# A change to a kernel

A Trainium2 kernel in raw Bass. Each change is traced through the code before it is run; then its result is given, and at the end why.

## The inputs

The reference program's inputs, by name, type and shape:

~~~text
x: float32 [4, 128, 128]
ctx_1024: float32 [4, 2048, 128]
mask_BxS2_if0: int32 [4, 2048]
mask_1x1xSxS2_ik0: int32 [1, 1, 128, 2048]
L0_xattn_Wk: float32 [128, 128]
L0_xattn_bk: float32 [128]
L0_xattn_Wv: float32 [128, 128]
L0_xattn_bv: float32 [128]
L0_xattn_Wq: float32 [128, 128]
L0_xattn_bq: float32 [128]
L0_xattn_Woff: float32 [80, 128]
L0_xattn_boff: float32 [80]
L0_xattn_Wo: float32 [128, 128]
L0_xattn_bo: float32 [128]
L0_attn_Wq: float32 [128, 128]
L0_attn_Wk: float32 [128, 128]
L0_attn_Wv: float32 [128, 128]
L0_attn_Wo: float32 [128, 128]
L0_attn_gn_weight: float32 [128]
L0_attn_gn_bias: float32 [128]
L0_ffn_Wg: float32 [8, 128]
L0_ffn_W1: float32 [8, 512, 128]
L0_ffn_b1: float32 [8, 512]
L0_ffn_Wo: float32 [128, 256]
L0_ffn_bo: float32 [128]
L1_xattn_Wq: float32 [128, 128]
L1_xattn_bq: float32 [128]
L1_xattn_Wk: float32 [128, 128]
L1_xattn_bk: float32 [128]
L1_xattn_Wv: float32 [128, 128]
L1_xattn_bv: float32 [128]
L1_xattn_Wo: float32 [128, 128]
L1_xattn_bo: float32 [128]
L1_attn_attention_mask: bool [2, 256]
L1_attn_ln1_w: float32 [128]
L1_attn_ln1_b: float32 [128]
L1_attn_ln2_w: float32 [128]
L1_attn_ln2_b: float32 [128]
L1_attn_conv_w: float32 [128, 2]
L1_attn_Wq: float32 [128, 64]
L1_attn_Wk: float32 [128, 64]
L1_attn_Wv: float32 [128, 128]
L1_attn_Wg: float32 [128, 128]
L1_attn_Wout: float32 [128, 128]
L1_attn_router_w: float32 [16, 8, 2]
L1_attn_w1: float32 [128, 352]
L1_attn_w3: float32 [128, 352]
L1_attn_w2: float32 [352, 128]
L1_ffn_router_w: float32 [8, 128]
L1_ffn_w1: float32 [8, 128, 512]
L1_ffn_w2: float32 [8, 512, 128]
~~~

## The kernel

This version passes the check below. Parts that the changes do not touch are left out, as marked.

~~~python
from contextlib import ExitStack
import concourse.bass as bass
import numpy as np
from concourse import mybir
F32 = mybir.dt.float32
BF16 = mybir.dt.bfloat16
I32 = mybir.dt.int32
ALU = mybir.AluOpType
ACT = mybir.ActivationFunctionType
AX = mybir.AxisListType
P = 128
B = 4
D = 128
S2 = 2048
H = 16
HD = D // H
NK = 5
E1 = H * NK
QL = 32
NE = 8
HID0 = 256
HID1 = 512
FF = 352
# ... lines 24 to 28 left out
TOK = B * P
# ... lines 30 to 33 left out
WARM = 13
LN_A, LN_B, LN_C, LN_D, LN_E, LN_E2, LN_F = range(7)
PAIR = (0, 1, 3, 6)
def bf16_bits(a):
    return (np.ascontiguousarray(a).view(np.uint32) >> 16).astype(np.uint16)
def constants():
# ... lines 40 to 57 left out
    mid = np.where(rr[:, None] < 60, 64 * hf[:, None] + jq // QL * QL + 14.96, odd)
# ... lines 59 to 82 left out
    t[1, ..., 0, :] = -np.sin(fr)[:, None, None, :]
# ... lines 84 to 89 stand in the diff
_at = 0
for _n, _w in (("bkv", 256), ("bq", D), ("bo", D), ("x_bo", D), ("ff_bo", D), ("x_bv", D), ("rw", 2 * D)):
    ROWS[_n] = slice(_at, _at + _w)
    _at += _w
NROWS = _at
EARLY = ROWS["x_bo"].stop
ROPE1 = slice(0, 1024)
BEFORE = slice(1024, 1088)
WE_R, WE_G, WE_O, WE_FF = 256, 288, 416, 544
COLS = {n: i for i, n in enumerate(
    ["bq", "gn_w", "gn_b", "x_bq", "x_bk", "eps", "ln1_w", "ln1_b", "conv0", "conv1", "ln2_w", "ln2_b"])}
B1COL = len(COLS)
NCOLS = B1COL + NE * 4
# ... lines 103 to 137 left out
    cols = [f("L0_xattn_bq"), f("L0_attn_gn_weight"), f("L0_attn_gn_bias"), f("L1_xattn_bq"), f("L1_xattn_bk"),
            np.full(D, EPS, np.float32), f("L1_attn_ln1_w"), f("L1_attn_ln1_b"), cw[0], cw[1],
            f("L1_attn_ln2_w"), f("L1_attn_ln2_b")]
# ... lines 141 to 143 left out
STAGES = "ABCDEF"
def program(nc, t, out):
    ctx = ExitStack()
    with ctx:
        def sb(name, shape, dt=F32):
            return ctx.enter_context(nc.sbuf_tensor(name, shape, dt))
        def sem(name):
            return ctx.enter_context(nc.semaphore(name))
# ... lines 152 to 154 left out
        FAI = sb("FAI", [1, 1], I32)
        FDI = sb("FDI", [1, 1], I32)
# ... lines 157 to 160 left out
        X = sb("X", [P, B, D])
        XH = sb("XH", [P, B, D])
# ... lines 163 to 168 left out
        ident = sb("ident", [P, P])
        rows = sb("rows_sb", [P, NROWS])
        bias_row = sb("bias_row", [1, EARLY])
        crows = sb("crows_sb", [P, 1088])
        cols = sb("cols_sb", [P, NCOLS])
        head = sb("head_sb", [P, 4])
        row = lambda n: rows[:, ROWS[n]]
        col = lambda n: cols[:, COLS[n]:COLS[n] + 1]
# ... lines 177 to 180 left out
        w_c = sb("w_c_sb", [P, 8 + 2 * D])
        w_d = sb("w_d_sb", [P, 4 * D])
        w_e = sb("w_e_sb", [P, WE_FF + 2 * FF])
        w_e2 = sb("w_e2_sb", [P, 3, D])
        w_f = sb("w_f_sb", [P, 8])
        def room(tile, width):
            at = [0]
            def take(shape):
                n = int(np.prod(shape[1:]))
                v = tile[:, at[0]:at[0] + n]
                at[0] += n
                assert at[0] <= width
                names = "abcd"[:len(shape) - 1]
                return v.rearrange(f"p ({' '.join(names)}) -> p {' '.join(names)}", **dict(zip(names, shape[1:])))
            return take
        SCR = sb("SCR", [P, 5120])
# ... lines 197 to 202 left out
        loc, mid, pick = place[:, 7:71], place[:, 71:135], place[:, 135:155]
        QpT = before_b([P, TOK])
        Qq = before_b([P, 2, H, 2, HD])
        Y = before_b([P, 4, 256])
# ... lines 207 to 210 left out
        R = sb("R", [P, 4, 256], BF16)
        SELR = sb("SELR", [P, 2048])
# ... lines 213 to 215 left out
        after_sel = room(SELR, 2048)
# ... lines 217 to 222 left out
        DEV = first([P, 4, 256])
# ... lines 224 to 241 left out
        GM = gd([P, S2])
        GMI = GM.bitcast(I32)
# ... lines 244 to 248 left out
        PT = later([P, 2, H, P])
        keep = room(KEEP, 5120)
        after = room(KEEP, 5120)
        w_c1 = later([P, NE * 2 * HID0])
        after_c = room(w_c1, 4096)
        after_a = room(SCR, 5120)
        GT = later([P, 2, 4, TOK])
        w_f1 = later([P, NE * HID1])
        w_f2 = later([P, NE * 4 * D])
# ... lines 258 to 264 left out
        GVS = VSF.rearrange("p (b h k d) -> p b h k d", b=B, h=H, k=NK)
# ... lines 266 to 276 left out
        T0 = after([P, B, P])
# ... lines 278 to 280 left out
        RS = after([P, P])
        OM = after([P, 4, P])
        in_scr = room(SCR, 5120)
        QB = in_scr([P, 2, H, P])
        QM, VZ = QB[:, 0].rearrange("p (j b) t -> p j (b t)", j=4), QB[:, 1].rearrange("p h t -> p (h t)").rearrange("p (i n) -> p i n", i=16)
        def own(v):
            ap = v.rearrange("p i (j r) -> p i j r", j=4)[:, :, :, 0:HD]
            step = [list(d) for d in ap.ap]
            step[2][0] += HD
            return bass.AP(tensor=ap.tensor, offset=ap.offset, ap=step)
        PR = sb("PR", [P, B, NE])
        EX = sb("EX", [P, B, NE])
        CMP = after_sel([P, B, NE, NE])
        CMQ = after_sel([P, B, NE, NE])
# ... lines 295 to 300 stand in the diff
        MB = sb("MB", [P, P], BF16)
        identh = sb("identh", [P, P], BF16)
        ONEH = sb("ONEH", [P, 1, P])
        kTd = sb("kTd", [P, B, P])
        vd = sb("vd", [P, B, P])
# ... lines 306 to 309 left out
        VMD = after([P, 16, P])
# ... lines 311 to 316 left out
        QK = after_a([P, B, 2, 64])
        QR = after_a([P, B, 2, 64])
# ... lines 319 to 326 stand in the diff
        SMM = after_a([P, 10, H])
        DT = after_a([P, 10, H])
        OO = after_c([P, B, D])
        OQ = after_c([P, B, D])
        HF = room(decay[:, :, :].rearrange("p h t -> p (h t)"), 2048)([P, 3, TOK])
        BK = ctx.enter_context(nc.psum_tensor("BK", [P, 8, 512], F32))
        bank = lambda i: BK[:, i, :]
        loads = {n: sem("in_" + n) for n in (
            "x", "ident", "rows", "crows", "cols", "w_q", "w_a", "win", "tail", "pos", "sel", "w_b", "w_c",
            "w_c1", "w_d", "w_e", "w_f1", "w_f2", "decay", "flags")}
# ... lines 337 to 339 left out
        ln_var, ln_rstd, ln_xhat = sem("ln_var"), sem("ln_rstd"), sem("ln_xhat")
        ln_xT_ps, ln_xT = sem("ln_xT_ps"), sem("ln_xT")
        consts_ready = sem("consts_ready")
        kvw_ps, kvw_ready = sem("kvw_ps"), sem("kvw_ready")
        kd_ps, kd_ready, vd_ready = sem("kd_ps"), sem("kd_ready"), sem("vd_ready")
        a_q_ps, a_qT, a_qq, a_off_ps, a_y, a_r = (sem("a_" + n) for n in ("q_ps", "qT", "qq", "off_ps", "y", "r"))
# ... lines 346 to 392 stand in the diff
        def sample_bank(n):
# ... lines 394 to 397 left out
        def vcopy(act, v):
            act.wait_ge(a_prod, v + 1)
            act.activation(VS[:, v // 4, v % 4].rearrange("p n d k -> p n d k"),
                           transposed_unit()[:, :, :, HD:2 * HD].rearrange("p k n d -> p n d k"), ACT.Copy).then_inc(a_vs, 1)
        sbank = lambda t: bank((0, 1, 2, 7)[t % 4])
        off_at = lambda g: bank((5, 6, 6, 4)[g])[:, g // 2 % 2 * 256:g // 2 % 2 * 256 + 256]
# ... lines 404 to 409 stand in the diff
        before_f = PAIRS
        @block.sync
        def _(sp):
            def load(dst, src, s):
                sp.dma_start(dst, src).then_inc(loads[s], 16)
# ... lines 415 to 424 left out
            load(head16[:, :], t["c_head16"], "flags")
            load(mtail[:, :], t["mask_q"][:, S2 - P:S2], "flags")
# ... lines 427 to 437 stand in the diff
                        sp.dma_start(GCH, t["ctxT"][:, bass.ds(b, 1), bass.ds(c * P, P)].rearrange("p b n -> p (b n)"))\
                          .then_inc(ga_in, 16)
                sp.wait_ge(ga_ctx, 1)
            sp.wait_ge(a_ctx, 4)
            load(w_c1, t["w_c1"], "w_c1")
            load(w_f1, t["w_f1"], "w_f1")
# ... lines 444 to 452 stand in the diff
                        sp.dma_start(GC, t["ctxT"][:, bass.ds(b, 1), bass.ds(c * P, P)].rearrange("p b n -> p (b n)"))\
                          .then_inc(gd_in, 16)
# ... lines 455 to 458 left out
        def _(pool):
            chain = [0]
            def settle(ins):
                chain[0] += 1
                ins.then_inc(pool_chain, 1)
                pool.wait_ge(pool_chain, chain[0])
# ... lines 465 to 469 left out
            def power(n):
                for h in range(2):
# ... lines 472 to 495 stand in the diff
                    pool.wait_ge(l_vex, 1)
# ... lines 497 to 512 left out
        def _(act):
            chain = [0]
            def settle(ins):
                chain[0] += 1
                ins.then_inc(act_chain, 1)
                act.wait_ge(act_chain, chain[0])
            def load(dst, src, s):
                act.dma_start(dst, src).then_inc(loads[s], 16)
# ... lines 521 to 548 left out
            for s in STAGES:
                if s == "A":
# ... lines 551 to 588 left out
                    evac(7, 0)
# ... lines 590 to 596 stand in the diff
                        act.wait_ge(ga_once, 2)
                        act.activation(SCOF, SCOF, ACT.Exp).then_inc(ga_exp, 1)
                    ctx_T("A", (3, 4))
                if s == "B":
# ... lines 601 to 615 left out
                    for b in range(B):
# ... lines 617 to 631 stand in the diff
                                    act.wait_ge(e_g, p - 3)
                                o = B1COL + 4 * e + 2 + p % 2
                                act.activation(SG[:, e % 2, p % 2, :], hbank(2 * p + 1), ACT.Sigmoid, bias=cols[:, o:o + 1])\
# ... lines 635 to 641 stand in the diff
                if s == "D":
# ... lines 643 to 664 left out
                    for b in range(B):
# ... lines 666 to 672 stand in the diff
                            with act.Fori(0, S2 // P) as c:
                                it = b * (S2 // P) + c
# ... lines 675 to 684 left out
                if s == "E":
# ... lines 686 to 696 left out
                    act.activation(LGE[:, :, :, :], LGT[:, :, :, :], ACT.Exp).then_inc(l_le, 1)
                    act.wait_ge(l_oc, 1)
# ... lines 699 to 705 stand in the diff
                    for j, (o, w) in enumerate(FFT):
                        act.wait_ge(l_ff_ps, 2 * j + 1)
                        act.activation(HF[0:w, j, :], BK[0:w, j, :], ACT.Silu).then_inc(l_ffs, 1)
        @block.vector
        def _(dve):
            chain = [0]
            def settle(ins):
                chain[0] += 1
                ins.then_inc(dve_chain, 1)
                dve.wait_ge(dve_chain, chain[0])
# ... lines 716 to 752 left out
            def mixing_weights():
                w, c0, c1 = (cols[:, COLS[n]:COLS[n] + 1] for n in ("ln1_w", "conv0", "conv1"))
                wb = cols[:, COLS["ln1_w"]:COLS["ln1_w"] + 2]
                dve.tensor_scalar(MIX[:, 0:2], wb, c1, None, ALU.mult)
                settle(dve.tensor_scalar(MIX[:, 2:4], wb, c0, None, ALU.mult))
                dve.tensor_tensor(MIX[:, 3:4], MIX[:, 3:4], MIX[:, 1:2], ALU.add)
# ... lines 759 to 773 stand in the diff
                shape[axis] = n
                return v.to_broadcast(shape)
# ... lines 776 to 790 left out
            def tail_values():
                dve.wait_ge(kd_ps, 2)
                dve.wait_ge(loads["crows"], 48)
                dve.tensor_tensor(vd[:, :, :], bank(6).rearrange("p (b n) -> p b n", b=B), over(row("x_bv"), B),
# ... lines 795 to 801 stand in the diff
# ... lines 802 to 821 left out
                    def queries():
                        dve.wait_ge(a_q_ps, 2)
                        for a in range(2):
                            ins = dve.tensor_copy(
                                Qq[:, a].rearrange("p h f d -> p f h d"),
# ... lines 827 to 835 stand in the diff
                        settle(dve.tensor_reduce(FLA[:, 0:1], MKB[:, :, :], AX.XY, ALU.max, apply_absolute_value=True))
# ... lines 837 to 883 left out
                    for u in range(STEPS):
# ... lines 885 to 898 left out
                        if u == 23:
# ... lines 900 to 906 stand in the diff
# ... lines 907 to 919 left out
# ... lines 920 to 926 stand in the diff
# ... lines 927 to 1012 left out
                if s == "B":
# ... lines 1014 to 1028 left out
                    for b in range(B):
# ... lines 1030 to 1034 left out
                                              decay[:, 4 * g:4 * g + 4, :], ALU.mult).then_inc(b_pt, 1)
# ... lines 1036 to 1042 stand in the diff
                    dve.tensor_scalar(CTT[:, :], T1[:, :, :].rearrange("p b t -> p (b t)"), col("gn_b"), None, ALU.add)\
                       .then_inc(b_on, 1)
                    residual("B", X)
                if s in "CF":
                    k = FFNS.index(s)
# ... lines 1048 to 1053 stand in the diff
                    dve.tensor_tensor(EX[:, :, :], lg, over(S1[:, :], NE, 2), ALU.subtract).then_inc(r_z, 1)
# ... lines 1055 to 1058 left out
                    other, own = over(PR[:, :, :], NE, 2), over(PR[:, :, :], NE, 3)
# ... lines 1060 to 1069 left out
                    settle(dve.tensor_reduce(S1[:, :], PR[:, :, :], AX.X, ALU.add))
# ... lines 1071 to 1114 stand in the diff
                    stats(LN_D, X, of_stage(s))
# ... lines 1116 to 1140 left out
                    for b in range(B):
# ... lines 1142 to 1150 left out
                        if b:
# ... lines 1152 to 1162 stand in the diff
                        dve.wait_ge(gd_m0, 2)
                        with dve.Fori(0, B) as b:
                            with dve.Fori(0, S2 // P) as c:
                                it = b * (S2 // P) + c
# ... lines 1167 to 1186 left out
                                                  None, ALU.mult).then_inc(gd_o, 1)
# ... lines 1188 to 1194 stand in the diff
                    dve.wait_ge(ln_xT_ps, xT_count(LN_E))
# ... lines 1196 to 1251 left out
                    dve.tensor_tensor(hv(OO), hv(OO), over(m2, HD, 2), ALU.subtract).then_inc(l_oc, 1)
                    dve.wait_ge(l_sq, 1)
# ... lines 1254 to 1260 stand in the diff
                        pair = slice(2 * h, 2 * h + 2)
                        dve.wait_ge(proj_ps, 2 * PROJ.index("E") + 1 + h)
# ... lines 1263 to 1275 left out
        def _(pe):
# ... lines 1277 to 1285 left out
            def stay_warm(bk, n=WARM):
                for _ in range(n):
                    pe.matmul(BK[:, bk, 0:P], ident[:, :], ident[:, :], start=True, stop=True)
# ... lines 1289 to 1316 left out
            for s in STAGES:
                if s == "A":
# ... lines 1319 to 1379 left out
                    def back(v):
# ... lines 1381 to 1387 left out
                        if v == 5:
# ... lines 1389 to 1395 stand in the diff
                    pe.wait_ge(a_sel, 1)
# ... lines 1397 to 1412 left out
                    def turned(h):
                        pe.wait_ge(a_ctx, 2 * h + 2)
# ... lines 1415 to 1421 stand in the diff
                        for b in range(B):
# ... lines 1423 to 1518 left out
                if s in "CF":
# ... lines 1520 to 1522 left out
                    norm_T(ln, 7)
# ... lines 1524 to 1538 stand in the diff
                                    pe.wait_ge(e_g, u // 2 - 2)
                                o = (4 * e + j // 2 + 2 * (j % 2)) * P
                            else:
                                if u >= 6:
                                    pe.wait_ge(e_act, before_f + u - 5)
                                o = u * P
                            ins = pe.matmul(hbank(u), w1[:, o:o + P], XT[:, :], start=True, stop=True)
# ... lines 1546 to 1580 stand in the diff
                                pe.wait_ge(d_exp, 4 * (b - 1) + g + 1)
# ... lines 1582 to 1613 left out
                    for b in range(B):
                        turn(b, (0, 1))
                        if b + 1 < B:
# ... lines 1617 to 1630 stand in the diff
                                pe.matmul(BK[:, 0, 0:P], w_d[:, 0:D], GC, start=True, stop=True)
                                pe.matmul(BK[:, 1, 0:P], GC, w_d[:, D:2 * D], start=True, stop=True).then_inc(gd_kv_ps, 1)
                            with pe.Fori(0, H) as h:
                                it = b * H + h
# ... lines 1635 to 1701 left out
~~~

## The check

Each version is built for the chip and then run in the instruction-level simulator with its race detector on. The run must end, and the outputs must be finite and agree with the reference within bounds. A version can fail by a data race, a semaphore race, a deadlock, NaN or inf, wrong values, a read of memory that it has not written, or a refusal by the build. The simulator fills memory that was never written with NaN and refuses most reads of bytes that still belong to an earlier tile.

## Change 1, to the kernel above

~~~diff
--- before.py
+++ after.py
@@ -84,6 +84,9 @@
     t[1, ..., 1, :] = np.sin(fr)[:, None, None, :]
     t[:, :, 0] *= hdk ** -0.5
     tri = np.arange(NE)[:, None] > np.arange(NE)[None, :]
+    r = np.arange(96)
+    c["c_gate"] = bf16_bits((r[:, None] % 32 == np.arange(NE)[None, :]).astype(np.float32))
+    c["c_rests"] = np.stack([-1.0 * (r >= 32), -1.0 * (r >= 64)], 1).astype(np.float32)
     c["c_rows"] = np.concatenate([t.reshape(-1), tri.reshape(-1)]).astype(np.float32)[None]
     return c
 ROWS = {}
@@ -295,6 +298,14 @@
         RK = sb("RK", [P, B, NE])
         S1 = sb("S1", [P, B])
         CW = sb("CW", [P, B, NE])
+        CW3 = R[:, :, :].rearrange("p g n -> p (g n)").bitcast(F32)[:, 0:B * 96].rearrange("p (b t e) -> p b t e", b=B, t=3)
+        gate = sb("gate", [96, NE], BF16)
+        rests = sb("rests", [96, 2])
+        CWB = after_sel([P, TOK])[0:96]
+        CW_HI, CW_MD = CWB.bitcast(BF16)[:, 0:TOK], CWB.bitcast(BF16)[:, TOK:2 * TOK]
+        CWR = after_sel([P, TOK])[0:96]
+        CWS = after_sel([P, TOK // 2])[0:96].bitcast(BF16)
+        SUM = room(PT.rearrange("p a h t -> p (a h t)"), 4096)([P, 2, TOK])
         SG = room(KVW[:, :, :, :, :].rearrange("p i h f n -> p (i h f n)"), 4096)([P, 2, 2, TOK])
         PO = SG.rearrange("p a j n -> p (a j n)")[:, 0:10 * D].rearrange("p (i n) -> p i n", i=10)
         mtail = sb("mtail", [P, P], I32)
@@ -319,8 +330,8 @@
         Q2 = after_a([P, B, 2, 64])
         VV = after_c([P, B, D])
         GS = after_c([P, B, D])
-        LGT = sb("LGT", [P, 2, B, H])
-        LGE = sb("LGE", [P, 2, B, H])
+        LGT = after_a([P, 2, B, H])
+        LGE = after_a([P, 2, B, H])
         PDT = after_a([P, 10, 64])
         NS = after_a([P, B, H])
         OH = after_a([P, B, H])
@@ -346,47 +357,47 @@
         a_sel = sem("a_sel")
         a_ix_ps, a_abs, a_w = sem("a_ix_ps"), sem("a_abs"), sem("a_w")
         a_samp_ps, a_sk, a_tr_ps, a_prod, a_vs = (sem("a_" + n) for n in ("samp_ps", "sk", "tr_ps", "prod", "vs"))
-        a_z, a_exp, a_dev, a_sco, a_soft, a_mix, a_ctx = (sem("a_" + n) for n in ("z", "exp", "dev", "sco", "soft", "mix", "ctx"))
+        a_z, a_exp, a_sco, a_soft, a_mix, a_ctx = (sem("a_" + n) for n in ("z", "exp", "sco", "soft", "mix", "ctx"))
         ctx_ready, ctxT_ps, ctxT_ready, proj_ps = (sem(n) for n in ("ctx_ready", "ctxT_ps", "ctxT_ready", "proj_ps"))
         xb_ready, x_ready = sem("xb_ready"), sem("x_ready")
         b_qk_ps, b_v_ps, b_rot, b_v = (sem("b_" + n) for n in ("qk_ps", "v_ps", "rot", "v"))
         b_blk, b_s_ps, b_pt, b_o_ps, b_oT = (
             sem("b_" + n) for n in ("blk", "s_ps", "pt", "o_ps", "oT"))
-        b_sq, b_var_ps, b_std, b_rs, b_wide_ps, b_on = (sem("b_" + n) for n in ("sq", "var_ps", "std", "rs", "wide_ps", "on"))
+        b_sq, b_var_ps, b_rs, b_wide_ps, b_on = (sem("b_" + n) for n in ("sq", "var_ps", "rs", "wide_ps", "on"))
+        std_ready = sem("std_ready")
         r_lg_ps, r_z, r_exp, r_cw = (sem("r_" + n) for n in ("lg_ps", "z", "exp", "cw"))
         e_h_ps, e_act, e_g, e_y_ps, e_sum = (sem("e_" + n) for n in ("h_ps", "act", "g", "y_ps", "sum"))
+        c_split, c_wide_ps, c_part, c_sum = (sem("c_" + n) for n in ("split", "wide_ps", "part", "sum"))
         d_mb, d_q_ps, d_q, d_blk, d_s_ps, d_mx, d_mn, d_exp = (
             sem("d_" + n) for n in ("mb", "q_ps", "q", "blk", "s_ps", "mx", "mn", "exp"))
         d_pT_ps, d_pT, d_pT2, d_o_ps, d_om = (sem("d_" + n) for n in ("pT_ps", "pT", "pT2", "o_ps", "om"))
         l_hc, l_vex, l_mix, l_qkv_ps, l_qkv, l_rot, l_rstdx = (
             sem("l_" + n) for n in ("hc", "vex", "mix", "qkv_ps", "qkv", "rot", "rstdx"))
-        l_ld, l_le, l_oc, l_sq, l_vs, l_std, l_ff_ps, l_ffs, l_ff, l_xa = (
-            sem("l_" + n) for n in ("ld", "le", "oc", "sq", "vs", "std", "ff_ps", "ffs", "ff", "xa"))
-        flag_rows, flag_sum, flag_a, flag_d = (sem("flag_" + n) for n in ("rows", "sum", "a", "d"))
+        l_ld, l_le, l_oc, l_sq, l_vs, l_ff_ps, l_ffs, l_ff, l_xa = (
+            sem("l_" + n) for n in ("ld", "le", "oc", "sq", "vs", "ff_ps", "ffs", "ff", "xa"))
+        flag_rows, flag_sum, flag_set = (sem("flag_" + n) for n in ("rows", "sum", "set"))
         ga_chain = sem("ga_chain")
         ga_in, ga_once_ps, ga_once, ga_go, ga_kv_ps, ga_kv = (
             sem("ga_" + n) for n in ("in", "once_ps", "once", "go", "kv_ps", "kv"))
         ga_ge, ga_d_ps, ga_abs, ga_w, ga_samp, ga_add, ga_exp, ga_ctx = (
             sem("ga_" + n) for n in ("ge", "d_ps", "abs", "w", "samp", "add", "exp", "ctx"))
         ga_zero = sem("ga_zero")
-        gd_in, gd_mask, gd_m0, gd_kv_ps, gd_k, gd_v = (sem("gd_" + n) for n in ("in", "mask", "m0", "kv_ps", "k", "v"))
+        gd_in, gd_m0, gd_kv_ps, gd_k, gd_v = (sem("gd_" + n) for n in ("in", "m0", "kv_ps", "k", "v"))
         gd_q, gd_s_ps, gd_chain, gd_neg, gd_exp, gd_tr, gd_p, gd_o_ps, gd_o, gd_oT_ps, gd_oT = (
             sem("gd_" + n) for n in ("q", "s_ps", "chain", "neg", "exp", "tr", "p", "o_ps", "o", "oT_ps", "oT"))
         stored = sem("stored")
-        PROJ = "ABDE"
-        BIASED = "E"
+        PROJ = "ABCDE"
+        BIASED = "CE"
         FFNS = "CF"
         nx = {s: i for i, s in enumerate(STAGES)}
         def stages_done(eng, n, half=1):
-            before = STAGES[:n]
-            done = len([q for q in before if (q in "CF") == (before[-1] in "CF")])
-            if before[-1] in "CF":
-                eng.wait_ge(e_sum, 2 * NE * done - 1 + half)
+            if n == len(STAGES):
+                eng.wait_ge(e_sum, 2 * NE - 1 + half)
             else:
-                eng.wait_ge(x_ready, 2 * done - 1 + half)
+                eng.wait_ge(x_ready, 2 * n - 1 + half)
         block = ctx.enter_context(nc.Block())
         def flagged(eng, ready, tile):
-            eng.wait_ge(ready, 1)
+            eng.wait_ge(flag_set, ready)
             return eng.value_load(tile[0:1, 0:1]) != 0
         xhat_count = lambda n: 4 * n + 4
         xT_count = lambda n: n + 1
@@ -404,6 +415,7 @@
         WBANKS = (3, 7, 4, 5)
         def halves_of(bk0, bk1):
             return [BK[:, bk, 256 * h:256 * h + 256].rearrange("p (b n) -> p b n", b=2) for h, bk in enumerate((bk0, bk1))]
+        down_halves = [BK[:, 2:4, 0:P], BK[:, 4:7:2, 0:P]]
         HBANKS = (0, 1, 2, 3, 6, 7)
         hbank = lambda u: bank(HBANKS[u % 6])
         PAIRS = 2 * NE
@@ -427,11 +439,13 @@
             load(w_b[:, :], t["w_b"], "w_b")
             load(head[:, :], t["c_head"], "decay")
             load(w_c[:, :], t["w_c"], "w_c")
+            load(gate[:, :], t["c_gate"].bitcast(BF16), "w_c")
+            load(rests[:, :], t["c_rests"], "w_c")
             load(w_e[:, 0:WE_R], t["w_e"][:, 0:WE_R], "w_e")
             load(w_e[:, WE_G:], t["w_e"][:, WE_R:], "w_e")
             load(w_e2[:, :, :], t["w_e2"], "w_e")
             load(w_f[:, :], t["w_f"], "w_e")
-            with sp.If(flagged(sp, flag_a, FAI)):
+            with sp.If(flagged(sp, 1, FAI)):
                 with sp.Fori(0, B) as b:
                     with sp.Fori(0, S2 // P) as c:
                         sp.wait_ge(ga_kv_ps, 1 + b * (S2 // P) + c)
@@ -444,9 +458,10 @@
             load(w_f2, t["w_f2"], "w_f2")
             sp.wait_ge(b_pt, 16)
             load(MKF, t["mask_q"], "flags")
-            with sp.If(flagged(sp, flag_d, FDI)):
+            with sp.If(flagged(sp, 2, FDI)):
                 sp.wait_ge(d_om, B)
-                sp.dma_start(GMI, t["mask_q"]).then_inc(gd_mask, 16)
+                sp.dma_start(GMI, t["mask_q"]).then_inc(gd_in, 16)
+                sp.wait_ge(gd_in, 16)
                 with sp.Fori(0, B) as b:
                     with sp.Fori(0, S2 // P) as c:
                         sp.wait_ge(gd_kv_ps, 1 + b * (S2 // P) + c)
@@ -472,24 +487,40 @@
                     pool.wait_ge(ln_var, 2 * n + 1 + h)
                     pair = slice(2 * h, 2 * h + 2)
                     pool.tensor_tensor(RSTD[:, pair], VE[:, pair], MHALF[:, pair], ALU.pow).then_inc(ln_rstd, 1)
+            def keys_and_values():
+                pool.wait_ge(b_o_ps, 4)
+                pool.wait_ge(kd_ready, 1)
+                for b in range(B):
+                    pool.tensor_tensor(QB[:, 0, 4 * b:4 * b + 4, :], kTd[:, b, :].unsqueeze(1).to_broadcast([P, 4, P]),
+                                       head[:, :].unsqueeze(2).to_broadcast([P, 4, P]), ALU.mult).then_inc(d_blk, 1)
+                settle(pool.memset(VMD, 0.0))
+                settle(pool.memset(ONEH[:, :, :], 0.0))
+                pool.wait_ge(vd_ready, 1)
+                pool.memset(own(ONEH[:, :, :]), 1.0).then_inc(d_blk, 1)
+                pool.tensor_copy(own(VMD), vd[:, :, :].rearrange("p b (g j d) -> p (b g) j d", g=4, j=4))\
+                    .then_inc(d_blk, 1)
             power(LN_A)
             for s in STAGES:
                 if s == "B":
                     power(LN_B)
+                    pool.memset(CW3[:, :, :, :], 0.0).then_inc(consts_ready, 1)
                 if s in "CF":
                     power(LN_C if s == "C" else LN_F)
+                if s == "C":
+                    pool.wait_ge(ln_xhat, xhat_count(LN_C))
+                    keys_and_values()
+                    pool.wait_ge(r_cw, 2)
+                    pool.wait_ge(loads["crows"], 48)
+                    settle(pool.tensor_tensor(XH[:, :, :], row("ff_bo").unsqueeze(1).to_broadcast([P, B, D]),
+                                              S1[:, :].unsqueeze(2).to_broadcast([P, B, D]), ALU.mult))
+                    pool.tensor_tensor(XH[:, :, :], XH[:, :, :], X[:, :, :], ALU.add).then_inc(xb_ready, 1)
+                    for e in range(1, NE - 2):
+                        for j in range(2):
+                            pool.wait_ge(c_part, 2 * e + j + 1)
+                            if e >= 2:
+                                pool.wait_ge(c_sum, 2 * (e - 1) + j - 1)
+                            pool.tensor_tensor(SUM[:, j, :], SUM[:, j, :], GT[:, e % 2, 2 + j, :], ALU.add).then_inc(c_sum, 1)
                 if s == "D":
-                    pool.wait_ge(b_o_ps, 4)
-                    pool.wait_ge(kd_ready, 1)
-                    for b in range(B):
-                        pool.tensor_tensor(QB[:, 0, 4 * b:4 * b + 4, :], kTd[:, b, :].unsqueeze(1).to_broadcast([P, 4, P]),
-                                           head[:, :].unsqueeze(2).to_broadcast([P, 4, P]), ALU.mult).then_inc(d_blk, 1)
-                    settle(pool.memset(VMD, 0.0))
-                    settle(pool.memset(ONEH[:, :, :], 0.0))
-                    pool.wait_ge(vd_ready, 1)
-                    pool.memset(own(ONEH[:, :, :]), 1.0).then_inc(d_blk, 1)
-                    pool.tensor_copy(own(VMD), vd[:, :, :].rearrange("p b (g j d) -> p (b g) j d", g=4, j=4))\
-                        .then_inc(d_blk, 1)
                     power(LN_D)
                 if s == "E":
                     power(LN_E)
@@ -590,7 +621,7 @@
                     evac(7, 1)
                     vcopy(act, 7)
                     exponentials(3)
-                    with act.If(flagged(act, flag_a, FAI)):
+                    with act.If(flagged(act, 1, FAI)):
                         with act.Fori(0, B * (S2 // P) * E1) as n:
                             act.wait_ge(ga_d_ps, n + 2)
                             act.activation(GW, BK[:, 0, 0:P], ACT.Abs, bias=GPOS).then_inc(ga_abs, 1)
@@ -617,15 +648,18 @@
                         act.wait_ge(b_oT, b + 1)
                         act.activation(T0[:, b, :], BK[:, 4 + b, 0:P], ACT.Square).then_inc(b_sq, 1)
                     act.wait_ge(b_var_ps, 1)
-                    act.activation(RS, BK[:, 0, 0:P], ACT.Sqrt, bias=col("eps")).then_inc(b_std, 1)
+                    act.activation(RS, BK[:, 0, 0:P], ACT.Sqrt, bias=col("eps")).then_inc(std_ready, 1)
                 if s in "CF":
                     k = FFNS.index(s)
                     norm_T(LN_C if s == "C" else LN_F, 7)
                     act.wait_ge(r_z, k + 1)
                     act.activation(EX[:, :, :], EX[:, :, :], ACT.Exp).then_inc(r_exp, 1)
                     for e in range(NE):
-                        n = k * NE + e
+                        n = e
                         if s == "C":
+                            if e == 1:
+                                act.wait_ge(c_wide_ps, 1)
+                                act.activation(CW_HI, BK[0:96, 5, :], ACT.Copy).then_inc(c_split, 1)
                             for p in (2 * e, 2 * e + 1):
                                 act.wait_ge(e_h_ps, p + 1)
                                 if p >= 4:
@@ -635,7 +669,7 @@
                                    .then_inc(e_act, 1)
                         else:
                             if e >= 2:
-                                act.wait_ge(e_y_ps, n - 1)
+                                act.wait_ge(e_y_ps, e - 1)
                             for u in range(4 * e, 4 * e + 4):
                                 act.wait_ge(e_h_ps, before_f + u + 1)
                                 act.activation(GT[:, e % 2, u % 4, :], hbank(u), ACT.Gelu).then_inc(e_act, 1)
@@ -666,7 +700,7 @@
                         turned(b)
                         if b + 1 < B:
                             exponentials(b + 1)
-                    with act.If(flagged(act, flag_d, FDI)):
+                    with act.If(flagged(act, 2, FDI)):
                         act.sem_inc(gd_k, 1)
                         act.wait_ge(d_om, B)
                         with act.Fori(0, B) as b:
@@ -699,7 +733,7 @@
                     act.activation(OQ[:, :, :], OO[:, :, :], ACT.Square).then_inc(l_sq, 1)
                     act.wait_ge(l_vs, 1)
                     act.activation(SM2[:, :, :], SM1[:, :, :], ACT.Sqrt, bias=col("eps"), scale=1.0 / HD)\
-                       .then_inc(l_std, 1)
+                       .then_inc(std_ready, 1)
                     ctx_T("E", 7)
                     act.wait_ge(ln_xT_ps, xT_count(LN_E2))
                     act.activation(XT[:, :], bank(5), ACT.Identity, scale=col("ln2_w"), bias=col("ln2_b")).then_inc(ln_xT, 1)
@@ -759,15 +793,15 @@
                 dve.wait_ge(loads["w_e"], 64)
                 dve.wait_ge(loads["crows"], 48)
                 rw = rows[:, ROWS["rw"]].rearrange("p (r n) -> p r n", r=2)
-                settle(dve.tensor_tensor(HF[:, 0:2, 0:D], over(w_e[:, D:2 * D], 2), rw, ALU.mult))
+                settle(dve.tensor_tensor(T0[:, 0:2, :], over(w_e[:, D:2 * D], 2), rw, ALU.mult))
                 dve.tensor_reduce(w_e[:, WE_R:WE_G].rearrange("p (r h) -> p r h", r=2),
-                                  HF[:, 0:2, 0:D].rearrange("p r (h d) -> p r h d", h=H), AX.X, ALU.add).then_inc(l_mix, 1)
+                                  T0[:, 0:2, :].rearrange("p r (h d) -> p r h d", h=H), AX.X, ALU.add).then_inc(l_mix, 1)
                 dve.wait_ge(l_mix, 1)
-            def residual(s, other, banks=(7, 5)):
+            def residual(s, other, at=halves_of(7, 5)):
                 for h in range(2):
                     pair = slice(2 * h, 2 * h + 2)
                     dve.wait_ge(proj_ps, 2 * PROJ.index(s) + 1 + h)
-                    dve.tensor_tensor(X[:, pair, :], halves_of(*banks)[h], other[:, pair, :], ALU.add).then_inc(x_ready, 1)
+                    dve.tensor_tensor(X[:, pair, :], at[h], other[:, pair, :], ALU.add).then_inc(x_ready, 1)
             def over(ap, n, axis=1):
                 v = ap.unsqueeze(axis)
                 shape = list(v.shape)
@@ -795,7 +829,7 @@
                                   ALU.add).then_inc(vd_ready, 1)
             def tail_flag():
                 dve.wait_ge(flag_sum, 2)
-                dve.tensor_copy(FDI[:, :], BK[0:1, 0, 0:1]).then_inc(flag_d, 1)
+                dve.tensor_copy(FDI[:, :], BK[0:1, 0, 0:1]).then_inc(flag_set, 1)
             for s in STAGES:
                 if s == "A":
                     dve.wait_ge(loads["pos"], 32)
@@ -827,9 +861,8 @@
                                 bank(6)[:, 256 * a:256 * a + 256].rearrange("p (f h d) -> p f h d", f=2, h=H))
                         ins.then_inc(a_qq, 1)
                     def reach():
-                        dve.tensor_tensor(DEV.rearrange("p g (b n) -> p (g b) n", b=B), Y.rearrange("p g (b n) -> p (g b) n", b=B),
-                                          over(mid, 4 * B), ALU.subtract).then_inc(a_dev, 1)
-                        dve.wait_ge(a_dev, 1)
+                        settle(dve.tensor_tensor(DEV.rearrange("p g (b n) -> p (g b) n", b=B), Y.rearrange("p g (b n) -> p (g b) n", b=B),
+                                          over(mid, 4 * B), ALU.subtract))
                         settle(dve.tensor_reduce(VM[:, :], DEV, AX.XY, ALU.max, apply_absolute_value=True))
                     def uncovered():
                         dve.wait_ge(loads["flags"], 64)
@@ -900,7 +933,7 @@
                             uncovered()
                         if u == 36:
                             dve.wait_ge(flag_sum, 1)
-                            dve.tensor_copy(FAI[:, :], BK[0:1, 6, 256:257]).then_inc(flag_a, 1)
+                            dve.tensor_copy(FAI[:, :], BK[0:1, 6, 256:257]).then_inc(flag_set, 1)
                         if v >= 2 and k == 0:
                             score(v - 2)
                         if v >= 3 and v % 2 and k in (1, 2):
@@ -920,7 +953,7 @@
                     soften(2, 5)
                     for step in range(2, 6):
                         soften(3, step)
-                    with dve.If(flagged(dve, flag_a, FAI)):
+                    with dve.If(flagged(dve, 1, FAI)):
                         chain_a = [0]
                         def settle_a(ins):
                             chain_a[0] += 1
@@ -1036,7 +1069,7 @@
                         if b:
                             take(b - 1)
                     take(B - 1)
-                    dve.wait_ge(b_std, 1)
+                    dve.wait_ge(std_ready, 1)
                     dve.reciprocal(RS, RS).then_inc(b_rs, 1)
                     dve.wait_ge(b_wide_ps, 1)
                     settle(dve.tensor_tensor(T1[:, :, :], BK[:, 0:4, 0:P], T1[:, :, :], ALU.mult))
@@ -1048,6 +1081,8 @@
                     ln = LN_C if s == "C" else LN_F
                     stats(ln, X, of_stage(s))
                     norm(ln, X, XH)
+                    if s == "C":
+                        mixing_weights()
                     dve.wait_ge(r_lg_ps, k + 1)
                     lg = BK[:, 4, 0:B * NE].rearrange("p (b e) -> p b e", b=B)
                     settle(dve.tensor_reduce(S1[:, :], lg, AX.X, ALU.max))
@@ -1071,44 +1106,62 @@
                     if s == "C":
                         settle(dve.tensor_scalar(S1[:, :], S1[:, :], 1e-9, None, ALU.add))
                     settle(dve.reciprocal(S1[:, :], S1[:, :]))
-                    dve.tensor_tensor(CW[:, :, :], PR[:, :, :], over(S1[:, :], NE, 2), ALU.mult).then_inc(r_cw, 1)
                     if s == "C":
+                        dve.wait_ge(consts_ready, 4)
+                        dve.tensor_tensor(CW3[:, :, :, 0:NE], over(PR[:, :, :], 3, 2),
+                                          over(over(S1[:, :], 3, 2), NE, 3), ALU.mult).then_inc(r_cw, 1)
                         dve.wait_ge(r_cw, 1)
-                        settle(dve.tensor_reduce(S1[:, :], CW[:, :, :], AX.X, ALU.add))
-                        for b in range(B):
-                            ins = dve.scalar_tensor_tensor(out=X[:, b, :], in0=row("ff_bo"), scalar=S1[:, b:b + 1],
-                                                           in1=X[:, b, :], op0=ALU.mult, op1=ALU.add)
-                        settle(ins)
+                        dve.tensor_reduce(S1[:, :], CW3[:, :, 0, 0:NE], AX.X, ALU.add).then_inc(r_cw, 1)
+                    else:
+                        dve.tensor_tensor(CW[:, :, :], PR[:, :, :], over(S1[:, :], NE, 2), ALU.mult).then_inc(r_cw, 1)
+                    def in_rows():
+                        dve.wait_ge(c_split, 1)
+                        settle(dve.scalar_tensor_tensor(out=CWR, in0=CW_HI, scalar=rests[:, 0:1], in1=BK[0:96, 5, :],
+                                                        op0=ALU.mult, op1=ALU.add))
+                        settle(dve.tensor_copy(CW_MD, CWR))
+                        dve.scalar_tensor_tensor(out=CWS, in0=CW_MD, scalar=rests[:, 1:2], in1=CWR, op0=ALU.mult, op1=ALU.add)\
+                           .then_inc(c_split, 1)
+                    def gated(e, j):
+                        p = 2 * e + j
+                        dve.wait_ge(e_act, p + 1)
+                        ba = cols[:, B1COL + 4 * e + j:B1COL + 4 * e + 1 + j]
+                        dve.scalar_tensor_tensor(out=GT[:, e % 2, j, :], in0=hbank(2 * p), scalar=ba,
+                                                 in1=SG[:, e % 2, j, :], op0=ALU.add, op1=ALU.mult).then_inc(e_g, 1)
+                    def share(e, j):
+                        dve.wait_ge(c_wide_ps, e + 2)
+                        dve.wait_ge(e_g, 2 * e + j + 1)
+                        if 3 <= e:
+                            dve.wait_ge(c_sum, 2 * (e - 3) + j + 1)
+                        dst = GT[:, e % 2, 2 + j, :] if e else SUM[:, j, :]
+                        dve.tensor_tensor(dst, bank(4 + e % 2), GT[:, e % 2, j, :], ALU.mult).then_inc(c_part, 1)
                     def weigh(e):
-                        n = k * NE + e
-                        dve.wait_ge(e_y_ps, n + 1)
-                        if n:
-                            dve.wait_ge(e_sum, 2 * n)
+                        dve.wait_ge(e_y_ps, e + 1)
+                        if e:
+                            dve.wait_ge(e_sum, 2 * e)
                         for b in range(B):
                             ins = dve.scalar_tensor_tensor(out=X[:, b, :], in0=BK[:, 4 + e % 2, b * P:(b + 1) * P],
                                                            scalar=CW[:, b, e:e + 1], in1=X[:, b, :],
                                                            op0=ALU.mult, op1=ALU.add)
                             if b % 2:
                                 ins.then_inc(e_sum, 1)
-                    dve.wait_ge(r_cw, k + 1)
+                    dve.wait_ge(r_cw, 2 * k + 1)
                     for e in range(NE):
-                        n = k * NE + e
                         if s == "C":
-                            if e >= 2:
-                                dve.wait_ge(e_y_ps, n - 1)
-                            for p in (2 * e, 2 * e + 1):
-                                dve.wait_ge(e_act, p + 1)
-                                ba = cols[:, B1COL + 4 * e + p % 2:B1COL + 4 * e + 1 + p % 2]
-                                dve.scalar_tensor_tensor(out=GT[:, e % 2, p % 2, :], in0=hbank(2 * p), scalar=ba,
-                                                         in1=SG[:, e % 2, p % 2, :], op0=ALU.add, op1=ALU.mult)\
-                                   .then_inc(e_g, 1)
-                        if e:
+                            gated(e, 0)
+                            gated(e, 1)
+                            if e == 0:
+                                in_rows()
+                            share(e, 0)
+                            share(e, 1)
+                        elif e:
                             weigh(e - 1)
                         if s == "C" and e == 2:
                             tail()
-                        if s == "C" and e == 3:
-                            mixing_weights()
-                    weigh(NE - 1)
+                    if s == "C":
+                        dve.wait_ge(xb_ready, BIASED.index("C") + 1)
+                        residual("C", XH, down_halves)
+                    else:
+                        weigh(NE - 1)
                 if s == "D":
                     dve.tensor_copy(identh[:, :], ident[:, :])
                     dve.tensor_scalar(MB[:, :], mtail[:, :], 0, MASKED, ALU.is_equal, ALU.mult).then_inc(d_mb, 1)
@@ -1152,11 +1205,11 @@
                             divide(b - 1)
                     divide(B - 1)
                     dve.wait_ge(d_om, B)
-                    with dve.If(flagged(dve, flag_d, FDI)):
+                    with dve.If(flagged(dve, 2, FDI)):
                         dve.sem_inc(gd_v, 1)
                         dve.sem_inc(gd_oT, 1)
                         dve.sem_inc(gd_o, 1)
-                        dve.wait_ge(gd_mask, 16)
+                        dve.wait_ge(gd_in, 16)
                         dve.tensor_scalar(GM, GMI, 0, KEPT, ALU.not_equal, ALU.mult).then_inc(gd_m0, 1)
                         dve.wait_ge(gd_m0, 1)
                         dve.tensor_scalar(GM, GM, NEG, None, ALU.add).then_inc(gd_m0, 1)
@@ -1188,7 +1241,7 @@
                             dve.wait_ge(gd_oT_ps, b + 1)
                             dve.tensor_copy(CTT[:, bass.ds(b * P, P)], BK[:, 1, 0:P]).then_inc(gd_oT, 1)
                         dve.wait_ge(gd_oT, 1 + B)
-                    residual("D", X, (0, 1))
+                    residual("D", X, halves_of(0, 1))
                 if s == "E":
                     stats(LN_E, X, of_stage(s))
                     norm(LN_E, X, XH)
@@ -1254,7 +1307,7 @@
                     dve.tensor_reduce(m1, hv(OQ), AX.X, ALU.add).then_inc(l_vs, 1)
                     dve.wait_ge(l_qkv, 5)
                     settle(dve.tensor_tensor(OO[:, :, :], OO[:, :, :], GS[:, :, :], ALU.mult))
-                    dve.wait_ge(l_std, 1)
+                    dve.wait_ge(std_ready, 2)
                     settle(dve.reciprocal(m1, m2))
                     dve.tensor_tensor(hv(CT), hv(OO), over(m1, HD, 2), ALU.mult).then_inc(ctx_ready, 1)
                     for h in range(2):
@@ -1389,7 +1442,7 @@
                             pe.wait_ge(flag_rows, 1)
                             pe.matmul(BK[0:1, 6, 256:257], FLA[:, :], ones[:, 0:1], start=True, stop=True).then_inc(flag_sum, 1)
                         if v == 6:
-                            pe.wait_ge(flag_a, 1)
+                            pe.wait_ge(flag_set, 1)
                         for k in range(NK):
                             ins = pe.transpose(BK[:, 5 + k // 4, k % 4 * P:k % 4 * P + P], SK[:, v % 4, k, :], ident[:, :])
                         ins.then_inc(a_tr_ps, 1)
@@ -1415,7 +1468,7 @@
                         for i in (2 * h, 2 * h + 1):
                             ins = pe.transpose(half_of(bank(3 + h), i // 2, i % 2), CT[:, i, :], ident[:, :])
                         ins.then_inc(ctxT_ps, 1)
-                    with pe.If(flagged(pe, flag_a, FAI)):
+                    with pe.If(flagged(pe, 1, FAI)):
                         pe.sem_inc(ga_kv_ps, 1)
                         pe.wait_ge(ga_once, 1)
                         pe.matmul(BK[:, 0, 0:B], ones[:, :], GSM[:, 3, :], start=True, stop=True).then_inc(ga_once_ps, 1)
@@ -1524,15 +1577,15 @@
                     pe.wait_ge(ln_xT, xT_count(ln))
                     wg = w_c[:, 0:8] if s == "C" else w_f[:, :]
                     w1 = w_c1 if s == "C" else w_f1
-                    pe.wait_ge(loads["w_c" if s == "C" else "w_e"], 16 if s == "C" else 64)
+                    pe.wait_ge(loads["w_c" if s == "C" else "w_e"], 48 if s == "C" else 64)
                     for b in range(B):
                         ins = pe.matmul(BK[:, 4, b * NE:(b + 1) * NE], XT[:, b * P:(b + 1) * P], wg, start=True, stop=True)
                     ins.then_inc(r_lg_ps, 1)
                     pe.wait_ge(loads["w_c1" if s == "C" else "w_f1"], 16)
                     if s == "F":
                         pe.wait_ge(loads["w_f2"], 16)
-                    def up(e):
-                        for j in range(4):
+                    def up(e, js=range(4)):
+                        for j in js:
                             u = 4 * e + j
                             if s == "C":
                                 if j % 2 == 0 and u >= 6:
@@ -1546,35 +1599,75 @@
                             if s == "F" or j % 2:
                                 ins.then_inc(e_h_ps, 1)
                     def down(e):
-                        n = k * NE + e
-                        m = 2 if s == "C" else 4
-                        if n >= 2:
-                            pe.wait_ge(e_sum, 2 * n - 2)
+                        if e >= 2:
+                            pe.wait_ge(e_sum, 2 * e - 2)
                         for b in range(B):
-                            for j in range(m):
+                            for j in range(4):
                                 if b == 0:
-                                    pe.wait_ge(e_g, 2 * e + j + 1) if s == "C" else pe.wait_ge(e_act, before_f + 4 * e + j + 1)
-                                w = w_c[:, 8 + j * D:8 + (j + 1) * D] if s == "C" else w_f2[:, (4 * e + j) * D:(4 * e + j + 1) * D]
+                                    pe.wait_ge(e_act, before_f + 4 * e + j + 1)
+                                w = w_f2[:, (4 * e + j) * D:(4 * e + j + 1) * D]
                                 ins = pe.matmul(BK[:, 4 + e % 2, b * P:(b + 1) * P], GT[:, e % 2, j, b * P:(b + 1) * P], w,
-                                                start=(j == 0), stop=(j == m - 1))
+                                                start=(j == 0), stop=(j == 3))
                         ins.then_inc(e_y_ps, 1)
+                    def widen_share(e):
+                        if e >= 2:
+                            pe.wait_ge(c_part, 2 * e - 2)
+                        pe.matmul(bank(4 + e % 2), gate[:, e:e + 1].to_broadcast([96, P]), CWS, start=True, stop=True)\
+                          .then_inc(c_wide_ps, 1)
                     up(0)
                     pe.wait_ge(r_z, k + 1)
-                    for e in range(NE):
-                        if e + 1 < NE:
-                            up(e + 1)
-                        down(e)
+                    if s == "C":
+                        up(1, (0, 1))
+                        pe.wait_ge(r_cw, 1)
+                        for b in range(B):
+                            ins = pe.transpose(BK[0:96, 5, b * P:(b + 1) * P], CW3[:, b, :, :].rearrange("p t e -> p (t e)"), ident[:, :])
+                        ins.then_inc(c_wide_ps, 1)
+                        up(1, (2, 3))
+                        pe.wait_ge(c_split, 2)
+                        widen_share(0)
+                        for e in range(1, NE):
+                            widen_share(e)
+                            if e + 1 < NE:
+                                up(e + 1)
+                        def joined(src, b, start, stop):
+                            for j in range(2):
+                                ins = pe.matmul(BK[:, (2, 3, 4, 6)[b], 0:P], src(j)[:, b * P:(b + 1) * P],
+                                                w_c[:, 8 + j * D:8 + (j + 1) * D], start=(start and j == 0), stop=(stop and j == 1))
+                            return ins
+                        total = lambda j: SUM[:, j, :]
+                        sixth, last = (lambda j: GT[:, 0, 2 + j, :]), (lambda j: GT[:, 1, 2 + j, :])
+                        pe.wait_ge(e_g, 2 * NE - 2)
+                        pe.wait_ge(c_sum, 2 * (NE - 3))
+                        joined(total, 0, True, False)
+                        joined(total, 1, True, False)
+                        pe.wait_ge(c_part, 2 * NE - 2)
+                        joined(total, 2, True, False)
+                        for b in range(3):
+                            joined(sixth, b, False, False)
+                        pe.wait_ge(e_g, 2 * NE - 1)
+                        joined(total, 3, True, False)
+                        joined(sixth, 3, False, False)
+                        pe.wait_ge(c_part, 2 * NE)
+                        for b in range(B):
+                            ins = joined(last, b, False, True)
+                            if b % 2:
+                                ins.then_inc(proj_ps, 1)
+                    else:
+                        for e in range(NE):
+                            if e + 1 < NE:
+                                up(e + 1)
+                            down(e)
                 if s == "D":
                     pe.wait_ge(flag_rows, 2)
                     pe.wait_ge(e_g, 2 * NE)
                     pe.matmul(BK[0:1, 0, 0:1], FLD[:, :], ones[:, 0:1], start=True, stop=True).then_inc(flag_sum, 1)
-                    stay_warm(3)
+                    stay_warm(1)
                     norm_T(LN_D, 7)
                     pe.wait_ge(ln_xT, xT_count(LN_D))
                     pe.matmul(bank(6), w_d[:, 2 * D:3 * D], XT[:, :], start=True, stop=True).then_inc(d_q_ps, 1)
                     pe.wait_ge(d_q, 1)
                     pe.wait_ge(d_mb, 1)
-                    pe.wait_ge(flag_d, 1)
+                    pe.wait_ge(flag_set, 2)
                     def scores(b):
                         for g in range(4):
                             if b:
@@ -1617,14 +1710,14 @@
                             scores(b + 1)
                         turn(b, (2, 3))
                         values(b)
-                    with pe.If(flagged(pe, flag_d, FDI)):
+                    with pe.If(flagged(pe, 2, FDI)):
                         pe.sem_inc(gd_kv_ps, 1)
                         pe.sem_inc(gd_s_ps, 1)
                         pe.wait_ge(gd_m0, 2)
                         with pe.Fori(0, B) as b:
                             with pe.Fori(0, S2 // P) as c:
                                 it = b * (S2 // P) + c
-                                pe.wait_ge(gd_in, it * 16 + 16)
+                                pe.wait_ge(gd_in, it * 16 + 32)
                                 pe.wait_ge(gd_k, 1 + it)
                                 pe.wait_ge(gd_v, 1 + it)
                                 pe.wait_ge(gd_oT, 1 + b)
~~~

### Trace

1. Hunks in order.
 - Constants: `c_gate` [96,8] as bf16 bits, and `c_rests` [96,2].
 - Tiles: `CW3` over R; `gate`, `rests`; CWB, CWR, CWS in SELR; SUM over PT; LGT/LGE moved into SCR.
 - Semaphores: `flag_set`, `std_ready` and `gd_in` each absorb others. `c_split`, `c_wide_ps`, `c_part`, `c_sum` are new. PROJ is "ABCDE", BIASED "CE", and `stages_done` is rewritten.
 - Sync: two more `w_c` loads; the mask moves onto `gd_in`.
 - Pool: `keys_and_values` in C, a CW3 memset in B, XH bias, SUM loop.
 - Act: CW_HI copy, new F counts.
 - DVE: mixing weights through T0 and earlier; `in_rows`, `gated`, `share`; residual C from banks 2, 3, 4, 6.
 - PE: `widen_share`, `joined`, `stay_warm(1)`, `gd_in` offset 32.

2. Merged semaphores. Can `flag_set` ≥ 1 or ≥ 2 be met by the wrong increment? Both come from DVE in program order. The second follows `dve.wait_ge(flag_sum, 2)`, whose PE increment is in stage D, so value 2 means FDI is written. `std_ready` has two act increments, B then E, with waits 1 and 2. On `gd_in` the sync engine executes `sp.wait_ge(gd_in, 16)` before any context load, so 16 is the mask alone. Trip it=0 gives 32, matching `it * 16 + 32`. Six semaphores go and six come, so their number is unchanged.

3. New loads. `w_c` receives 3×16=48 and PE waits 48. DVE reads `rests` with no load wait; is it ordered? `in_rows` waits `c_split` 1, act gave that after `c_wide_ps` 1, and PE gave that after its 48. `gate` uses `.bitcast(BF16)` on the source, so no DMA cast arises.

4. CW3 bytes. R holds 1024 bf16 = 512 fp32, and 4·96=384 are taken. Pool zeroes it after `power(LN_B)`, hence after stage A's residual and the PE work feeding it. DVE waits `consts_ready` 4, which assumes three earlier increments in omitted lines. DVE then fills columns 32t+e with shapes [P,4,3,8] on each side. `r_cw` is 1 when filled and 2 when S1 is summed. F adds the third, and its wait is 2·1+1=3. Every byte that the transposes read is memset or written.

5. The three-way split. The transposes put 96 rows in bank 5. HI=bf16(v). CWR is v for rows below 32, else v−HI. MD=bf16(CWR). CWS is CWR below row 64, else CWR−MD, cast to bf16. Thus the three bands hold high, middle and remainder. The gate column has ones at rows e, 32+e and 64+e, and the other rows are zero. The sum is the fp32 weight to nearly full precision, broadcast to 128 partitions. Each same-engine read after write has a settle, as the Trainium skill's VectorE page demands.

6. Bank 5 and start-up. PE issues up(0), pairs 2 and 3 of `up` around the transposes, then waits `c_split` 2. Pair 3 (u=6) needs `e_g` ≥ 1; DVE gives it from `gated(0,0)` after `r_cw` 1. Act does pairs 0 and 1, then copies bank 5; DVE reads it only after `c_split` 1; PE rewrites it in `widen_share(1)` only after 2. Bank 4's logits were last read by the subtraction that raises `r_z`, and PE waits for it. No cycle or bank collision is present.

7. Middle trips. e=2: `widen_share(2)` waits `c_part` 2, so bank 4 was read by both shares of e=0. `up(3)` starts u=14 after `e_g` 5, which `gated(2,0)` gives; it follows `share(1)`, needing `c_wide_ps` 3, already given. e=3: `share` waits `c_sum` 1 and 2, Pool's reads of GT slots for e=1. e=7 waits 9 and 10, Pool's e=5. e=2 has no wait, but e=0 wrote SUM instead of GT. GT slots 0 and 1 now pass only between DVE instructions, with `e_g` 2e+j+1 before the read.

8. Pool. For e=2, j=0 the wait is `c_sum` 1; for j=1 it is 2, so each SUM half is settled before its next add. The total is 5·2=10, equal to `2 * (NE - 3)`. Could `keys_and_values` block Pool while DVE needs `c_sum`? Besides `b_o_ps` 4, its waits on other engines are on `kd_ready` and `vd_ready`. Even if omitted `tail()` supplied them, that is at e=2, before `share(3)`. Formerly Pool reached this code straight after `power(LN_C)`, with the same `b_o_ps` 4 guard, so the move makes it no earlier in time.

9. XH and X. Pool overwrites XH after `r_cw` 2, which follows the logits, hence XT and the transposes of XH. DVE writes X only after `xb_ready` 1, which follows Pool's read of X. BIASED.index("C")+1=1.

10. Final banks. `e_g` 14 covers pairs through 13, which use banks 2 and 3. Bank 4 is written after `c_part` 14, covering `share(6)`. Bank 6 held pair 14 and is written after `e_g` 15. Each bank has one group: start on total j=0, stop on last j=1. SUM waits 10, sixth waits 14, last waits 16. Increments after b=1 and b=3 make `proj_ps` 5 and 6, matching index 2. `BK[:, 4:7:2]` selects 4 and 6.

11. Next stages. In D the warm-up uses bank 1, after `e_g` 16 and hence after act's last sigmoid read; bank 3 may still be read by residual C, and is avoided. `x_ready` reaches 6 after C. F starts `e_sum` and `e_y_ps` at zero, and `stages_done` for 6 asks 15 or 16. Act's `e - 1` and PE's `2 * e - 2` agree.

12. Aliases. SUM covers PT, whose stage B readers finished before X changed; D's writers follow `proj_ps`. T0 was consumed by B's variance matmul before `b_on`. LGT and LGE in SCR follow D's QB reads through the residual. The visible SELR takes are 256+256+512+512+256=1792 of 2048; omitted takes cannot be counted. No decisive printed fault appears.

13. Forecast: pass. The riskiest new access is Pool's read and DVE's reuse of GT slots 2 and 3, closed by `dve.wait_ge(c_sum, 2 * (e - 3) + j + 1)`. What remains is the unseen count of `consts_ready` and room in SELR.

Verdict before the run: it passes the check (chance of passing: 79 in 100).

### Result

The version passed the check. It also gave the right result on a Trainium2 chip.

## Why change 1 passed

A near version failed with a data race:

~~~text
PsumBankConflict: PSUM bank conflict (core 0): DVE READ(BK) and the earlier PE WRITE(BK) both use PSUM bank 3, partitions 0-31, and nothing orders them: the earlier instruction is PE instruction #606 and engine DVE is only synchronized with PE instructions through #596.
Prior Instruction I-3168 :  PE Matmult out=[dt.float32@BK_set+1536:[[4096, 128], [1, 128]]] in=[dt.float32@ident_set:[[128, 128], [1, 128]], dt.float32@ident_set:[[128, 128], [1, 128]]] start_tensor_calc=True stop_tensor_calc=True tile_size=(128, 128) tile_position=(0, 0) 
[cut]
~~~

From that version to this one:

~~~diff
--- before.py
+++ after.py
@@ -462,4 +462,5 @@
                 sp.wait_ge(d_om, B)
                 sp.dma_start(GMI, t["mask_q"]).then_inc(gd_in, 16)
+                sp.wait_ge(gd_in, 16)
                 with sp.Fori(0, B) as b:
                     with sp.Fori(0, S2 // P) as c:
@@ -1661,5 +1662,5 @@
                     pe.wait_ge(e_g, 2 * NE)
                     pe.matmul(BK[0:1, 0, 0:1], FLD[:, :], ones[:, 0:1], start=True, stop=True).then_inc(flag_sum, 1)
-                    stay_warm(3)
+                    stay_warm(1)
                     norm_T(LN_D, 7)
                     pe.wait_ge(ln_xT, xT_count(LN_D))
~~~

The place most easily broken is PE's entry into stage D. Stage C now leaves its result in banks 2, 3, 4 and 6, and DVE reads them late: `residual("C", XH, down_halves)`, whose first half is `BK[:, 2:4, 0:P]`. PE enters D behind `pe.wait_ge(e_g, 2 * NE)`. That proves only that the gate products are done, not that DVE has read the joined sums.

The near version then ran `stay_warm(3)`, which writes `BK[:, 3, 0:P]`. The message names this pair's PE side: a matmul of ident by ident at `BK_set+1536`, which is 3·512, bank 3. Its DVE side is a read of BK in that bank, likely the first half of residual C.

`stay_warm(1)` uses bank 1. Its last user is u=31 (31 % 6 = 1), pair 15's gate input. The sigmoid that reads it precedes `e_act` 16, which DVE awaits before raising `e_g` to 16, so the wait covers it. The other differing line, `sp.wait_ge(gd_in, 16)`, separates two DMAs that count on one semaphore; it touches no PSUM bank, so it is not what this message reports. The Trainium skill's PSUM page gives the rule: two engines must not touch one bank and quadrant at once. In the earlier passing kernel `weigh` read banks 4 and 5, so bank 3 was free after `e_g` 16.

The trace in hindsight. The forecast was right. Step 11 decided it: bank 1 is freed by `e_g` 16, while bank 3 may still be read by residual C. Step 10's bank and `proj_ps` counts (5 and 6) recount correctly, as do step 7's and step 8's. Step 13 named the reuse of GT slots 2 and 3 as the riskiest access: that reuse is closed, and the near version broke elsewhere. Step 4 (`consts_ready` 4) and step 12 (omitted SELR takes, PT readers) leaned on left-out lines, as did step 8 on `tail()`. The pass settles the SELR room and the count of `consts_ready`. Whether the flagged branch, with `gd_in` 16 and 32, was exercised is not shown.

To carry over. When a change makes another engine read a PSUM bank later than before, check every following PE write to that bank, dummy warm-up matmuls included, against a wait that covers the new last reader.
